# A change to a kernel

A Trainium2 kernel in Tile. Each change is traced through the code before it is run; then its result is given, and at the end why.

## The inputs

From the reference program:

~~~python
kernel_name = 'mk_adj_preln_d1_adj_768_a9e594'
def setup_inputs(seed: int = 0):
    np.random.seed(seed)
    _w = jnp.asarray
    def _rec_inputs():
        import jax
        import jax.numpy as jnp
        _gk = jax.random.key(seed)
        x = -0.0004039 + 1 * jax.random.normal(jax.random.fold_in(_gk, 1), (128, 64, 768), jnp.float32)
        _a = jax.random.bernoulli(jax.random.fold_in(_gk, 2), 0.0625, (128, 64, 64))
        _a = jnp.logical_or(_a, jnp.swapaxes(_a, -1, -2))
        _a = jnp.logical_or(_a, jnp.eye(64, dtype=bool))
        _af = _a.astype(jnp.float32)
        adj = _af
        return x, adj
    x, adj = _rec_inputs()
    def _L0_gnn_setup():
        import jax, jax.numpy as jnp
        import numpy as np
        B, S, H, L = (32, 512, 768, 2)
        def _layer_norm(z, a, b, eps=0.001):
            mu = jnp.mean(z, axis=-1, keepdims=True)
            sigma = jnp.std(z, axis=-1, keepdims=True, ddof=1)
            return (z - mu) / (sigma + eps) * a + b
        key = jax.random.key(seed)
        ks = jax.random.split(key, 6)
        hidden_state = jax.random.normal(ks[0], (B, S, H), dtype=jnp.float32)
        adjacency_matrix = (jax.random.uniform(ks[1], (B, S, S)) < 0.2).astype(jnp.float32)
        W_left = 0.05 * jax.random.normal(ks[2], (L, H, H), dtype=jnp.float32)
        W_right = 0.05 * jax.random.normal(ks[3], (L, H, H), dtype=jnp.float32)
        W_lin = 0.05 * jax.random.normal(ks[4], (L, H, H), dtype=jnp.float32)
        b_lin = jnp.zeros((L, H), dtype=jnp.float32)
        ln_a = jnp.ones((L, H), dtype=jnp.float32)
        ln_b = jnp.zeros((L, H), dtype=jnp.float32)
        return {'hidden_state': hidden_state, 'adjacency_matrix': adjacency_matrix, 'W_left': W_left, 'W_right': W_right, 'W_lin': W_lin, 'b_lin': b_lin, 'ln_a': ln_a, 'ln_b': ln_b}
    _L0_gnn_all = _L0_gnn_setup()
    _L0_gnn_in = {k: v for k, v in _L0_gnn_all.items() if k in ('W_left', 'W_right', 'W_lin', 'b_lin', 'ln_a', 'ln_b', )}
    del _L0_gnn_all
    return {
        "x": x,
        "adj": adj,
        "L0_gnn_W_left": _L0_gnn_in["W_left"],
        "L0_gnn_W_right": _L0_gnn_in["W_right"],
        "L0_gnn_W_lin": _L0_gnn_in["W_lin"],
        "L0_gnn_b_lin": _L0_gnn_in["b_lin"],
        "L0_gnn_ln_a": _L0_gnn_in["ln_a"],
        "L0_gnn_ln_b": _L0_gnn_in["ln_b"],
    }
~~~

## The kernel

This version passes the check below.

~~~python
import math
from collections import deque
from contextlib import ExitStack
import concourse.bass as bass
import concourse.tile as tile
from concourse import mybir
from concourse._compat import with_exitstack
from concourse.masks import make_identity
F32 = mybir.dt.float32
I32 = mybir.dt.int32
AF = mybir.ActivationFunctionType
ALU = mybir.AluOpType
@with_exitstack
def kernel_body(
    ctx: ExitStack,
    tc: tile.TileContext,
    x: bass.AP,
    adj2: bass.AP,
    w_left: bass.AP,
    w_right: bass.AP,
    w_lin: bass.AP,
    b_lin: bass.AP,
    ln_a: bass.AP,
    ln_b: bass.AP,
    out: bass.AP,
):
    nc = tc.nc
    B, S, H = x.shape
    L = w_lin.shape[0]
    P = 128
    C = H // P
    CH = C // 2
    HH = H // 2
    PAIR = P // S
    Q = 4
    T = Q * P
    TH = T // 2
    NB = B * S // T
    assert L == 2 and PAIR == 2 and C == 6 and HH <= 512
    EPS_IN, EPS_LN, EPS_ATT = 1e-5, 1e-3, 1e-10
    ISTEMPER = 1.0 / math.sqrt(H)
    const = ctx.enter_context(tc.tile_pool(name="const", bufs=1))
    wpool = ctx.enter_context(tc.tile_pool(name="weights", bufs=1))
    big = ctx.enter_context(tc.tile_pool(name="big", bufs=2))
    stat = ctx.enter_context(tc.tile_pool(name="stat", bufs=4))
    dram = ctx.enter_context(tc.tile_pool(name="dram", bufs=1, space=bass.MemoryType.DRAM))
    ps_st = ctx.enter_context(tc.tile_pool(name="ps_st", bufs=1, space=bass.MemoryType.PSUM))
    ps_aux = ctx.enter_context(tc.tile_pool(name="ps_aux", bufs=2, space=bass.MemoryType.PSUM))
    ctx.enter_context(tc.manual_schedule())
    NBB = T // S
    adj_t = adj2.rearrange("(n h s) j k i -> n h j s (k i)", h=PAIR, s=Q)
    queue = deque()
    def pump(n):
        for _ in range(min(n, len(queue))):
            queue.popleft()()
    def flush(keep=0):
        pump(len(queue) - keep)
    SRC = {"l": w_left, "r": w_right, "n": w_lin}
    W = {}
    def load_w(l, kind):
        v = SRC[kind][l].rearrange("(c p) o -> p c o", p=P)
        t = {}
        for s in ("A11", "A21", "A22", "A12", "S1", "S2", "S4"):
            t[s] = wpool.tile([P, CH, HH], F32, name=f"w_{kind}_{s}")
        for s in ("A11", "A21", "A22", "A12"):
            i, o = int(s[2]) - 1, int(s[1]) - 1
            nc.sync.dma_start(t[s], v[:, i * CH:(i + 1) * CH, o * HH:(o + 1) * HH])
        W[l, kind] = t
    def centre(l):
        t = W[l, "n"]
        for a, b in (("A11", "A21"), ("A12", "A22")):
            m = stat.tile([P, 2, CH], F32, name="wm", bufs=2)
            def means(a=a, b=b, m=m):
                nc.vector.reduce_sum(m[:, 0], t[a], axis=mybir.AxisListType.X)
                nc.vector.reduce_sum(m[:, 1], t[b], axis=mybir.AxisListType.X)
                nc.vector.tensor_add(m[:, 0], m[:, 0], m[:, 1])
                nc.vector.tensor_scalar_mul(m[:, 0], m[:, 0], 1.0 / H)
            queue.append(means)
            for s in (a, b):
                queue.append(lambda s=s, m=m: nc.gpsimd.tensor_sub(
                    t[s], t[s], m[:, 0].unsqueeze(2).to_broadcast([P, CH, HH])))
    def sums_w(l, kind, eng):
        t = W[l, kind]
        t["S3"] = t["A21"]
        for o, f, a, b in (("S1", "tensor_add", "S3", "A22"), ("S2", "tensor_sub", "S1", "A11"),
                           ("S3", "tensor_sub", "A11", "S3"), ("S4", "tensor_sub", "A12", "S2")):
            queue.append(lambda o=o, f=f, a=a, b=b: getattr(eng, f)(t[o], t[a], t[b]))
    ORDER = (("X", "A11", "B11"), ("Y", "S2", "T2"), ("Z", "S1", "T1"), ("V", "S3", "T3"),
             ("X", "A12", "B21"), ("Z", "S4", "B22"), ("V", "A22", "T4"))
    HT, TS = {}, {}
    def tokens_of(key):
        ht = HT[key]
        r = {f"B{i + 1}{t + 1}": ht[:, i * CH:(i + 1) * CH, t * TH:(t + 1) * TH]
             for i in range(2) for t in range(2)}
        r.update(TS.get(key, {}))
        return r
    def sums_t(key, eng=nc.gpsimd):
        ts = TS[key] = {}
        def sub(o, m, n):
            ts[o] = big.tile([P, CH, TH], F32, name="ts", bufs=6)
            b = tokens_of(key)
            eng.tensor_sub(b[o], b[m], b[n])
        for o, m, n in (("T1", "B12", "B11"), ("T2", "B22", "T1"), ("T3", "B22", "B12"), ("T4", "B21", "T2")):
            queue.append(lambda o=o, m=m, n=n: sub(o, m, n))
    def column(name, src):
        t = const.tile([P, C], F32, name=name)
        nc.sync.dma_start(t, src.rearrange("(c p) -> p c", p=P))
        return t
    KEPT = [[dram.tile([P, C, T], F32, name=f"h{l}_{u}") for u in range(NB)] for l in range(L)]
    ROWS = [dram.tile([NBB, S, H], F32, name=f"z_{u}") for u in range(NB)]
    ATT = [[dram.tile([P, Q, S], F32, name=f"att{l}_{u}") for u in range(NB)] for l in range(L)]
    ident = const.tile([P, P], F32, name="ident")
    make_identity(nc, ident)
    eps_in = const.tile([P, 1], F32, name="eps_in")
    nc.gpsimd.memset(eps_in, EPS_IN)
    floor = const.tile([P, 1], F32, name="floor")
    nc.gpsimd.memset(floor, 1e-30)
    diff = const.tile([P, S], I32, name="diff")
    tri = const.tile([P, 2, S], F32, name="tri")
    for h in range(PAIR):
        r = slice(h * S, (h + 1) * S)
        nc.gpsimd.iota(diff[r], pattern=[[-1, S]], base=0, channel_multiplier=1)
    nc.vector.tensor_scalar(tri[:, 0, :], diff, 0.0, None, op0=ALU.is_le)
    nc.vector.tensor_scalar(tri[:, 1, :], diff, 0.0, None, op0=ALU.is_gt)
    a_col, b_col = column("a_col", ln_a[0]), column("b_col", ln_b[0])
    def mean_var(mv, halves):
        st = stat.tile([P, 2, 6], F32, name="st")
        for n in range(2):
            nc.vector.bn_stats(st[:, n, :], halves[n])
        nc.vector.bn_aggr(mv, st)
    XR = {}
    def load_rows(l, u, pool):
        XR[l, u] = []
        for g in range(2):
            t = pool.tile([P, 2, H], F32, name="x", bufs=2)
            for a in range(4):
                i = 4 * g + a
                src = x[u * NBB + i] if l == 0 else ROWS[u][i]
                nc.sync.dma_start(t[a * 32:(a + 1) * 32], src.rearrange("(k j) h -> j k h", k=2))
            XR[l, u].extend([t[:, 0, :], t[:, 1, :]])
    def load_h(which, l, u):
        ht = HT[which, l, u] = big.tile([P, C, T], F32, name="ht")
        nc.sync.dma_start(ht, KEPT[l][u])
    def affine(which, l, u):
        for c in range(C if l else 0):
            queue.append(lambda c=c: nc.scalar.activation(
                HT[which, l, u][:, c, :], HT[which, l, u][:, c, :], AF.Relu,
                bias=b_col[:, c:c + 1], scale=a_col[:, c:c + 1]))
    def transpose_rows(l, u, pool):
        key, xr = (1, l, u), XR[l, u]
        if l == 0:
            mv = stat.tile([P, Q, 2], F32, name="mv0", bufs=2)
            sd = stat.tile([P, Q], F32, name="sd0", bufs=2)
            rs = stat.tile([P, Q], F32, name="rs0", bufs=2)
            nb = stat.tile([P, Q], F32, name="nb0", bufs=2)
            def scale(q0, q1):
                nc.scalar.activation(sd[:, q0:q1], mv[:, q0:q1, 1], AF.Sqrt, bias=eps_in)
                nc.vector.reciprocal(rs[:, q0:q1], sd[:, q0:q1])
                nc.vector.scalar_tensor_tensor(nb[:, q0:q1], mv[:, q0:q1, 0], -1.0, rs[:, q0:q1],
                                               op0=ALU.mult, op1=ALU.mult)
            def norm(q):
                nc.scalar.activation(xr[q], xr[q], AF.Relu, bias=nb[:, q:q + 1], scale=rs[:, q:q + 1])
            for q in range(Q):
                queue.append(lambda q=q: mean_var(mv[:, q, :], [xr[q][:, :HH], xr[q][:, HH:]]))
                if u == 0:
                    queue.append(lambda q=q: scale(q, q + 1))
                    queue.append(lambda q=q: norm(q))
            if u:
                queue.append(lambda: scale(0, Q))
                for q in range(Q):
                    queue.append(lambda q=q: norm(q))
        if (l, u) == (0, 0):
            ht = HT[key] = big.tile([P, C, T], F32, name="ht")
            def turn(c0):
                p = ps_aux.tile([P, 2, T], F32, name="aux")
                for c in range(2):
                    for q in range(Q):
                        nc.tensor.transpose(p[:, c, q * P:(q + 1) * P],
                                            xr[q][:, (c0 + c) * P:(c0 + c + 1) * P], ident)
                for c in range(2):
                    nc.scalar.copy(ht[:, c0 + c, :].rearrange("p (a q j) -> p q a j", a=4, q=Q),
                                   p[:, c].rearrange("p (q a j) -> p q a j", a=4, q=Q))
            for c in range(0, C, 2):
                queue.append(lambda c=c: turn(c))
            queue.append(lambda: nc.sync.dma_start(KEPT[l][u], ht))
            return
        xb = pool.tile([P, H // 32, Q, 32], F32, name="n" if pool is big else "xb", bufs=2 if pool is big else 1)
        def store():
            to = KEPT[l][u].rearrange("(b i) c t -> i c b t", b=4)
            for a in range(4):
                nc.sync.dma_start(to[:, :, :, a * P:(a + 1) * P],
                                  xb[a * 32:(a + 1) * 32].rearrange("i (c b) q j -> i c b (q j)", b=4))
        for q in range(Q):
            queue.append(lambda q=q: nc.vector.transpose(
                xb[:, :, q, :], xr[q].rearrange("p (b j) -> p b j", j=32)))
        queue.append(store)
        queue.append(lambda: load_h(1, l, u))
        queue.extend([lambda: None] * 4)
        affine(1, l, u)
    def pass_one(l, aside):
        with tc.tile_pool(name=f"one{l}", bufs=2, reuse_waits="tile") as sp:
            ADJ, WM = {}, {}
            def load(u):
                if (l, u) not in XR:
                    load_rows(l, u, sp)
                ADJ[u] = sp.tile([P, Q, 2, S], F32, name="adj")
                for h in range(PAIR):
                    nc.sync.dma_start(ADJ[u][h * S:(h + 1) * S].rearrange("p s k i -> p s (k i)"), adj_t[u, h])
            def masks(u):
                WM[u] = sp.tile([P, Q, 2, S], F32, name="wm")
                for k in range(2):
                    t = tri[:, k].unsqueeze(1).to_broadcast([P, Q, S])
                    nc.gpsimd.tensor_tensor(WM[u][:, :, k], ADJ[u][:, :, 1 - k], t, op=ALU.mult)
            def prepare(u, eng=nc.gpsimd):
                if (1, l, u) not in TS:
                    transpose_rows(l, u, sp)
                    sums_t((1, l, u), eng)
                queue.append(lambda: masks(u))
            M = {}
            def project(u, k, g, between=None):
                b, w = tokens_of((1, l, u)), W[l, "lr"[k]]
                bank = {}
                for i, (at, a, t) in enumerate(ORDER):
                    new = at not in bank
                    if new:
                        bank[at] = ps_st.tile([P, 512], F32, name=at)
                    p = bank[at][:, :TH]
                    for c in range(CH):
                        nc.tensor.matmul(p, w[a][:, c, g * P:(g + 1) * P], b[t][:, c, :],
                                         start=(new and c == 0), stop=(c == CH - 1),
                                         skip_group_check=True)
                    if i == 2 and k == 0 and g == 0:
                        M[u] = [big.tile([P, CH, T // S, 2, S], F32, name="n") for _ in range(2)]
                    if i >= 3:
                        half, first = ((1, 4), (0, 0), (0, 4), (1, 0))[i - 3]
                        to = M[u][half][:, g, first:first + 4, k, :]
                        pb = p.rearrange("p (b s) -> p b s", s=S)
                    if i == 0:
                        s1 = sp.tile([P, TH], F32, name="s1", bufs=1)
                        nc.scalar.copy(s1, p)
                    elif i == 1:
                        u2 = sp.tile([P, TH], F32, name="u2", bufs=1)
                        nc.vector.tensor_add(u2, p, s1)
                    elif i == 2:
                        u4 = sp.tile([P, TH], F32, name="u4", bufs=1)
                        nc.vector.tensor_add(u4, p, u2)
                    elif i == 4:
                        nc.scalar.copy(to, pb)
                    else:
                        nc.vector.tensor_add(to, pb, (u4 if i == 3 else u2).rearrange("p (b s) -> p b s", s=S))
                    if i == 1 and between:
                        between()
                    pump(1)
            def scores(u):
                ht, m = HT[1, l, u], M[u]
                p = ps_aux.tile([P, 2, T], F32, name="aux")[:, 0].rearrange("p (q m) -> p q m", q=Q)
                for q in range(Q):
                    for c in range(C):
                        for h in range(PAIR):
                            b = q * PAIR + h
                            nc.tensor.matmul(p[h * S:(h + 1) * S, q, :], ht[:, c, b * S:(b + 1) * S],
                                             m[c // CH][:, c % CH, b].rearrange("p k j -> p (k j)"),
                                             start=(c == 0), stop=(c == C - 1))
                wm, adj = WM[u], ADJ[u]
                def chain():
                    um = sp.tile([P, Q, 2, S], F32, name="um", bufs=1)
                    nc.vector.tensor_tensor(um.rearrange("p q k j -> p (q k j)"), p.rearrange("p q m -> p (q m)"),
                                            wm.rearrange("p q k j -> p (q k j)"), op=ALU.mult)
                    yield
                    v = sp.tile([P, Q, S], F32, name="v", bufs=1)
                    nc.vector.tensor_add(v, um[:, :, 0], um[:, :, 1])
                    yield
                    nc.scalar.activation(v, v, AF.Exp, scale=ISTEMPER)
                    yield
                    nc.vector.tensor_mul(v, v, adj[:, :, 1, :])
                    s = stat.tile([P, Q], F32, name="s", bufs=2)
                    nc.vector.reduce_sum(s, v, axis=mybir.AxisListType.X)
                    yield
                    nc.vector.tensor_scalar_add(s, s, EPS_ATT)
                    nc.vector.reciprocal(s, s)
                    nc.vector.tensor_tensor(v, v, s.unsqueeze(2).to_broadcast([P, Q, S]), op=ALU.mult)
                    yield
                    at = sp.tile([P, 2, Q, 32], F32, name="at", bufs=1)
                    nc.vector.transpose(at.rearrange("p g q i -> p q g i"),
                                        v.rearrange("p q (g j) -> p q g j", g=2))
                    to = ATT[l][u].rearrange("(b g j) q (h i) -> b h g j q i", b=2, g=2, h=2)
                    for a in range(4):
                        for g in range(2):
                            nc.sync.dma_start(to[a // 2, a % 2, g], at[a * 32:(a + 1) * 32, g])
                it = chain()
                for _ in range(6):
                    queue.append(lambda: next(it, None))
            for u in range(NB):
                if u == 0:
                    load(0)
                    if l == 0:
                        load_w(0, "l")
                        prepare(0, nc.vector)
                        flush(keep=5)
                        tokens = [queue.popleft() for _ in range(5)]
                        sums_w(0, "l", nc.vector)
                        sums = [queue.popleft() for _ in range(4)]
                        queue.extend(sums[:2] + tokens[:2] + [sums[2], tokens[2], sums[3], tokens[3], tokens[4]])
                        load_w(0, "r")
                        sums_w(0, "r", nc.gpsimd)
                    else:
                        prepare(0)
                    flush()
                    load(1)
                for g in range(CH):
                    project(u, 0, g, (lambda: scores(u - 1)) if u and g == 0 else None)
                    if g == 0:
                        if u and u + 1 < NB:
                            load(u + 1)
                        if u + 1 < NB:
                            prepare(u + 1)
                        else:
                            load_h(2, l, 0)
                            queue.extend([lambda: None] * 4)
                            affine(2, l, 0)
                            sums_t((2, l, 0))
                        if u in aside:
                            aside[u]()
                for g in range(CH):
                    project(u, 1, g)
                flush()
            scores(NB - 1)
            flush()
    def pass_two(l, aside):
        last = l == L - 1
        with tc.tile_pool(name=f"two{l}", bufs=2, reuse_waits="tile") as sp:
            rows = {}
            def row(name, src, n0=0, n1=H):
                t = sp.tile([P, n1 - n0], F32, name=name, bufs=1)
                nc.sync.dma_start(t, bass.AP(tensor=src.tensor, offset=src.offset + n0, ap=[[0, P], [1, n1 - n0]]))
                rows[name] = t
            row("b1", b_lin[l], 0, HH)
            row("b2", b_lin[l], HH, H)
            bm = stat.tile([P, 2], F32, name="bm", bufs=1)
            nc.vector.reduce_sum(bm[:, 0:1], rows["b1"], axis=mybir.AxisListType.X)
            nc.vector.reduce_sum(bm[:, 1:2], rows["b2"], axis=mybir.AxisListType.X)
            nc.vector.tensor_add(bm[:, 0:1], bm[:, 0:1], bm[:, 1:2])
            nc.vector.tensor_scalar_mul(bm[:, 0:1], bm[:, 0:1], -1.0 / H)
            nc.gpsimd.tensor_sub(rows["b2"], rows["b2"], rows["b1"])
            nc.vector.tensor_scalar_add(rows["b1"], rows["b1"], bm[:, 0:1])
            if last:
                row("a", ln_a[l])
                row("b", ln_b[l])
            AT, HL = {}, {}
            def load(u):
                if (2, l, u) not in HT:
                    load_h(2, l, u)
                AT[u] = sp.tile([P, Q, S], F32, name="at", bufs=3)
                nc.sync.dma_start(AT[u], ATT[l][u])
            def context(u, r):
                hl, at = HL[u], AT[u]
                lo, hi = slice(0, S), slice(S, P)
                cx = [ps_aux.tile([P, 2, T], F32, name="aux") for _ in range(2)]
                for n in range(2):
                    for (j, k, i) in ((lo, 0, lo), (hi, 0, hi), (lo, 1, hi), (hi, 1, lo)):
                        q = r + 2 * k
                        m = n if j == lo else 1 - n
                        nc.tensor.matmul(cx[k][i, m, :HH], at[j, q, :], hl[j, q, m * HH:(m + 1) * HH],
                                         start=True, stop=True)
                return [c[:, :, :HH] for c in cx]
            def batch(r, k, h):
                return 4 * (h if k == 0 else 1 - h) + r + 2 * k
            def finish(u, r):
                cx = context(u, r)
                zs = [sp.tile([P, H], F32, name="z", bufs=2 if last else 4) for _ in range(2)]
                xs = []
                if last:
                    for k in range(2):
                        xr = sp.tile([P, H], F32, name="xr", bufs=2)
                        for h in range(PAIR):
                            nc.sync.dma_start(xr[h * S:(h + 1) * S], x[u * NBB + batch(r, k, h)])
                        xs.append(xr)
                two = "p (n d) -> p n d"
                ss = stat.tile([P, 2], F32, name="ss")
                sd = stat.tile([P, 2], F32, name="sd1")
                rs = stat.tile([P, 2], F32, name="rs1")
                for k in range(2):
                    nc.scalar.activation(zs[k].rearrange(two, n=2), cx[k], AF.Square, accum_out=ss[:, k:k + 1])
                nc.scalar.activation(sd, ss, AF.Sqrt, bias=floor, scale=1.0 / (H - 1.0))
                nc.vector.tensor_scalar_add(rs, sd, EPS_LN)
                nc.vector.reciprocal(rs, rs)
                if last:
                    def scaled(k):
                        nc.vector.scalar_tensor_tensor(
                            zs[k].rearrange(two, n=2), cx[k], rs[:, k:k + 1],
                            rows["a"].rearrange(two, n=2), op0=ALU.mult, op1=ALU.mult)
                        nc.gpsimd.tensor_add(zs[k], zs[k], rows["b"])
                    def done(k):
                        nc.vector.scalar_tensor_tensor(xs[k], zs[k], 0.0, xs[k], op0=ALU.max, op1=ALU.add)
                        for h in range(PAIR):
                            nc.sync.dma_start(out[u * NBB + batch(r, k, h)], xs[k][h * S:(h + 1) * S])
                    queue.append(lambda: scaled(0))
                    queue.append(lambda: scaled(1))
                    queue.append(lambda: None)
                    queue.append(lambda: done(0))
                    queue.append(lambda: done(1))
                    return
                def scaled(k):
                    nc.scalar.activation(zs[k].rearrange(two, n=2), cx[k], AF.Copy, scale=rs[:, k:k + 1])
                    for h in range(PAIR):
                        nc.sync.dma_start(ROWS[u][batch(r, k, h)], zs[k][h * S:(h + 1) * S])
                queue.append(lambda: scaled(0))
                queue.append(lambda: scaled(1))
            def linear(u, r, before, aside):
                b, w = tokens_of((2, l, u)), W[l, "n"]
                if r == 0:
                    HL[u] = big.tile([P, Q, H], F32, name="n")
                hl = HL[u]
                bank = {}
                for i, (at, a, t) in enumerate(ORDER):
                    new = at not in bank
                    if new:
                        bank[at] = ps_st.tile([P, 512], F32, name=at)
                    p = bank[at][:, :HH]
                    for c in range(CH):
                        nc.tensor.matmul(p, b[t][:, c, r * P:(r + 1) * P], w[a][:, c, :],
                                         start=(new and c == 0), stop=(c == CH - 1),
                                         skip_group_check=True)
                    if i == 0:
                        s1 = sp.tile([P, HH], F32, name="s1", bufs=1)
                        nc.vector.tensor_add(s1, p, rows["b1"])
                    elif i == 1:
                        u2 = sp.tile([P, HH], F32, name="u2", bufs=1)
                        nc.vector.tensor_add(u2, p, s1)
                        u2b = sp.tile([P, HH], F32, name="u2b", bufs=1)
                        nc.gpsimd.tensor_add(u2b, u2, rows["b2"])
                    elif i == 2:
                        u4 = sp.tile([P, HH], F32, name="u4", bufs=1)
                        nc.vector.tensor_add(u4, p, u2b)
                    elif i == 3:
                        nc.vector.tensor_add(hl[:, 2 + r, HH:], p, u4)
                    elif i == 4:
                        nc.vector.tensor_add(hl[:, r, :HH], p, rows["b1"])
                    elif i == 5:
                        nc.vector.tensor_add(hl[:, 2 + r, :HH], p, u2)
                    else:
                        nc.vector.tensor_add(hl[:, r, HH:], p, u2b)
                    if i == 0 and before:
                        before()
                    elif i:
                        pump(1)
                    if aside:
                        aside.popleft()()
            load(0)
            for u in range(NB):
                for r in range(2):
                    before = None
                    if u or r:
                        before = lambda: finish(*((u, 0) if r else (u - 1, 1)))
                    kept = list(queue)
                    queue.clear()
                    beside = deque()
                    nxt = (2, l, u + 1) if u + 1 < NB else None if last else (1, 1, 0)
                    if r == 0:
                        if u + 1 < NB:
                            load(u + 1)
                            affine(*nxt)
                        elif nxt:
                            load_rows(1, 0, sp)
                            transpose_rows(1, 0, big)
                        if u + 1 < NB:
                            queue.extendleft([lambda: None] * (7 - len(queue)))
                        if u in aside:
                            loaded = aside[u]()
                    else:
                        if nxt:
                            sums_t(nxt)
                        if u in aside:
                            loaded()
                    beside.extend(queue)
                    queue.clear()
                    queue.extend(kept)
                    linear(u, r, before, beside)
                    while beside:
                        beside.popleft()()
            finish(NB - 1, 1)
            flush()
    def one_aside(l):
        def begin():
            load_w(l, "n")
            centre(l)
            sums_w(l, "n", nc.gpsimd)
        return begin
    def two_aside(kind):
        def begin():
            load_w(1, kind)
            return lambda: sums_w(1, kind, nc.gpsimd)
        return begin
    pass_one(0, {1: one_aside(0)})
    pass_two(0, {1: two_aside("l"), 2: two_aside("r")})
    pass_one(1, {1: one_aside(1)})
    pass_two(1, {})
def kernel(x, adj, L0_gnn_W_left, L0_gnn_W_right, L0_gnn_W_lin, L0_gnn_b_lin, L0_gnn_ln_a, L0_gnn_ln_b):
    import numpy as np
    import concourse.bacc as bacc
    from concourse.bass_utils import run_bass_kernel_spmd
    x, adj = np.asarray(x), np.asarray(adj)
    given = {
        "x": x,
        "adj2": np.stack([adj.transpose(0, 2, 1), adj], axis=2),
        "w_left": np.asarray(L0_gnn_W_left).transpose(0, 2, 1),
        "w_right": np.asarray(L0_gnn_W_right).transpose(0, 2, 1),
        "w_lin": np.asarray(L0_gnn_W_lin).transpose(0, 2, 1),
        "b_lin": np.asarray(L0_gnn_b_lin),
        "ln_a": np.asarray(L0_gnn_ln_a),
        "ln_b": np.asarray(L0_gnn_ln_b),
    }
    nc = bacc.Bacc("TRN2", target_bir_lowering=False, num_devices=1)
    arrays, args = {}, []
    for name, a in given.items():
        arrays[f"in_{name}_dram"] = a = np.ascontiguousarray(a)
        args.append(nc.dram_tensor(f"in_{name}_dram", a.shape, mybir.dt.from_np(a.dtype), kind="ExternalInput").ap())
    args.append(nc.dram_tensor("out_0_dram", x.shape, F32, kind="ExternalOutput").ap())
    with tile.TileContext(nc) as tc:
        kernel_body(tc, *args)
    r = run_bass_kernel_spmd(nc, [arrays], core_ids=[0])
    return r.results[0]["out_0_dram"]
~~~

## The check

Each version is built for the chip and then run in the instruction-level simulator with its race detector on. The run must end, and the outputs must be finite and agree with the reference within bounds. A version can fail by a data race, a semaphore race, a deadlock, NaN or inf, wrong values, a read of memory that it has not written, or a refusal by the build. The simulator fills memory that was never written with NaN and refuses most reads of bytes that still belong to an earlier tile. Tile gives a tile its slot at its first write; tiles of one tag take their slots in the order in which the code first writes them, while other ready work may be reordered; a deadlock over slots is found when the kernel is built.

## Change 1, to the kernel above

~~~diff
--- before.py
+++ after.py
@@ -141,11 +141,13 @@
     def load_h(which, l, u):
         ht = HT[which, l, u] = big.tile([P, C, T], F32, name="ht")
         nc.sync.dma_start(ht, KEPT[l][u])
-    def affine(which, l, u):
-        for c in range(C if l else 0):
-            queue.append(lambda c=c: nc.scalar.activation(
-                HT[which, l, u][:, c, :], HT[which, l, u][:, c, :], AF.Relu,
-                bias=b_col[:, c:c + 1], scale=a_col[:, c:c + 1]))
+    def affine(which, l, u, step=1):
+        def part(c0):
+            for c in range(c0, c0 + step):
+                ht = HT[which, l, u][:, c, :]
+                nc.scalar.activation(ht, ht, AF.Relu, bias=b_col[:, c:c + 1], scale=a_col[:, c:c + 1])
+        for c in range(0, C if l else 0, step):
+            queue.append(lambda c=c: part(c))
     def transpose_rows(l, u, pool):
         key, xr = (1, l, u), XR[l, u]
         if l == 0:
@@ -184,7 +186,7 @@
                 queue.append(lambda c=c: turn(c))
             queue.append(lambda: nc.sync.dma_start(KEPT[l][u], ht))
             return
-        xb = pool.tile([P, H // 32, Q, 32], F32, name="n" if pool is big else "xb", bufs=2 if pool is big else 1)
+        xb = pool.tile([P, H // 32, Q, 32], F32, name="xb", bufs=1)
         def store():
             to = KEPT[l][u].rearrange("(b i) c t -> i c b t", b=4)
             for a in range(4):
@@ -194,15 +196,10 @@
             queue.append(lambda q=q: nc.vector.transpose(
                 xb[:, :, q, :], xr[q].rearrange("p (b j) -> p b j", j=32)))
         queue.append(store)
-        queue.append(lambda: load_h(1, l, u))
-        queue.extend([lambda: None] * 4)
-        affine(1, l, u)
     def pass_one(l, aside):
         with tc.tile_pool(name=f"one{l}", bufs=2, reuse_waits="tile") as sp:
-            ADJ, WM = {}, {}
-            def load(u):
-                if (l, u) not in XR:
-                    load_rows(l, u, sp)
+            ADJ, WM, CHAIN = {}, {}, {}
+            def load_adj(u):
                 ADJ[u] = sp.tile([P, Q, 2, S], F32, name="adj")
                 for h in range(PAIR):
                     nc.sync.dma_start(ADJ[u][h * S:(h + 1) * S].rearrange("p s k i -> p s (k i)"), adj_t[u, h])
@@ -211,11 +208,19 @@
                 for k in range(2):
                     t = tri[:, k].unsqueeze(1).to_broadcast([P, Q, S])
                     nc.gpsimd.tensor_tensor(WM[u][:, :, k], ADJ[u][:, :, 1 - k], t, op=ALU.mult)
-            def prepare(u, eng=nc.gpsimd):
-                if (1, l, u) not in TS:
-                    transpose_rows(l, u, sp)
-                    sums_t((1, l, u), eng)
+            def softmax(u):
+                return [lambda: next(CHAIN[u], None)] * 6
+            def prepare(u):
+                transpose_rows(l, u, sp)
+                queue.append(lambda: load_h(1, l, u))
+                if u + 1 < NB:
+                    queue.append(lambda: load_rows(l, u + 1, sp))
+                queue.extend(softmax(u - 2) if u > 1 else [lambda: None] * 6)
+                queue.append(lambda: load_adj(u))
+                queue.extend([lambda: None] * 6)
+                affine(1, l, u)
                 queue.append(lambda: masks(u))
+                sums_t((1, l, u))
             M = {}
             def project(u, k, g, between=None):
                 b, w = tokens_of((1, l, u)), W[l, "lr"[k]]
@@ -287,65 +292,71 @@
                     for a in range(4):
                         for g in range(2):
                             nc.sync.dma_start(to[a // 2, a % 2, g], at[a * 32:(a + 1) * 32, g])
-                it = chain()
-                for _ in range(6):
-                    queue.append(lambda: next(it, None))
+                CHAIN[u] = chain()
+            if (l, 0) not in XR:
+                load_rows(l, 0, sp)
+            load_adj(0)
+            if l == 0:
+                load_w(0, "l")
+                transpose_rows(0, 0, sp)
+                flush()
+                sums_t((1, 0, 0), nc.vector)
+                tokens = [queue.popleft() for _ in range(4)]
+                sums_w(0, "l", nc.vector)
+                sums = [queue.popleft() for _ in range(4)]
+                queue.extend(sums[:2] + tokens[:2] + [sums[2], tokens[2], sums[3], tokens[3]])
+                load_w(0, "r")
+                sums_w(0, "r", nc.gpsimd)
+            queue.append(lambda: masks(0))
+            flush()
+            load_rows(l, 1, sp)
             for u in range(NB):
                 if u == 0:
-                    load(0)
-                    if l == 0:
-                        load_w(0, "l")
-                        prepare(0, nc.vector)
-                        flush(keep=5)
-                        tokens = [queue.popleft() for _ in range(5)]
-                        sums_w(0, "l", nc.vector)
-                        sums = [queue.popleft() for _ in range(4)]
-                        queue.extend(sums[:2] + tokens[:2] + [sums[2], tokens[2], sums[3], tokens[3], tokens[4]])
-                        load_w(0, "r")
-                        sums_w(0, "r", nc.gpsimd)
-                    else:
-                        prepare(0)
-                    flush()
-                    load(1)
-                for g in range(CH):
-                    project(u, 0, g, (lambda: scores(u - 1)) if u and g == 0 else None)
-                    if g == 0:
-                        if u and u + 1 < NB:
-                            load(u + 1)
-                        if u + 1 < NB:
-                            prepare(u + 1)
-                        else:
-                            load_h(2, l, 0)
-                            queue.extend([lambda: None] * 4)
-                            affine(2, l, 0)
-                            sums_t((2, l, 0))
-                        if u in aside:
+                    queue.extend([lambda: None] * 7)
+                if u + 1 < NB:
+                    prepare(u + 1)
+                else:
+                    queue.extend([lambda: None] * 6)
+                    queue.append(lambda: load_h(2, l, 0))
+                    queue.extend(softmax(u - 1) + [lambda: None] * 4)
+                    affine(2, l, 0)
+                    sums_t((2, l, 0))
+                late = [queue.pop() for _ in range(2)][::-1]
+                for k in range(2):
+                    for g in range(CH):
+                        project(u, k, g, (lambda: scores(u - 1)) if u and k == g == 0 else None)
+                        if k == g == 0 and u in aside:
                             aside[u]()
-                for g in range(CH):
-                    project(u, 1, g)
+                        if k == 1 and g == CH - 2:
+                            flush()
+                            queue.extend([lambda: None] * 3 + late)
                 flush()
             scores(NB - 1)
+            queue.extend(softmax(NB - 1))
             flush()
+    rows = {}
+    def row(name, src, n0, n1, pool):
+        t = rows[name] = pool.tile([P, n1 - n0], F32, name=name, bufs=1)
+        nc.sync.dma_start(t, bass.AP(tensor=src.tensor, offset=src.offset + n0, ap=[[0, P], [1, n1 - n0]]))
+    def bias(l):
+        row("b1", b_lin[l], 0, HH, big)
+        row("b2", b_lin[l], HH, H, big)
+        b1, b2 = rows["b1"], rows["b2"]
+        bm = stat.tile([P, 2], F32, name="bm", bufs=1)
+        def centred():
+            nc.vector.reduce_sum(bm[:, 0:1], b1, axis=mybir.AxisListType.X)
+            nc.vector.reduce_sum(bm[:, 1:2], b2, axis=mybir.AxisListType.X)
+            nc.vector.tensor_add(bm[:, 0:1], bm[:, 0:1], bm[:, 1:2])
+            nc.vector.tensor_scalar_mul(bm[:, 0:1], bm[:, 0:1], -1.0 / H)
+            nc.gpsimd.tensor_sub(b2, b2, b1)
+            nc.vector.tensor_scalar_add(b1, b1, bm[:, 0:1])
+        queue.append(centred)
     def pass_two(l, aside):
         last = l == L - 1
         with tc.tile_pool(name=f"two{l}", bufs=2, reuse_waits="tile") as sp:
-            rows = {}
-            def row(name, src, n0=0, n1=H):
-                t = sp.tile([P, n1 - n0], F32, name=name, bufs=1)
-                nc.sync.dma_start(t, bass.AP(tensor=src.tensor, offset=src.offset + n0, ap=[[0, P], [1, n1 - n0]]))
-                rows[name] = t
-            row("b1", b_lin[l], 0, HH)
-            row("b2", b_lin[l], HH, H)
-            bm = stat.tile([P, 2], F32, name="bm", bufs=1)
-            nc.vector.reduce_sum(bm[:, 0:1], rows["b1"], axis=mybir.AxisListType.X)
-            nc.vector.reduce_sum(bm[:, 1:2], rows["b2"], axis=mybir.AxisListType.X)
-            nc.vector.tensor_add(bm[:, 0:1], bm[:, 0:1], bm[:, 1:2])
-            nc.vector.tensor_scalar_mul(bm[:, 0:1], bm[:, 0:1], -1.0 / H)
-            nc.gpsimd.tensor_sub(rows["b2"], rows["b2"], rows["b1"])
-            nc.vector.tensor_scalar_add(rows["b1"], rows["b1"], bm[:, 0:1])
             if last:
-                row("a", ln_a[l])
-                row("b", ln_b[l])
+                row("a", ln_a[l], 0, H, sp)
+                row("b", ln_b[l], 0, H, sp)
             AT, HL = {}, {}
             def load(u):
                 if (2, l, u) not in HT:
@@ -367,7 +378,7 @@
                 return 4 * (h if k == 0 else 1 - h) + r + 2 * k
             def finish(u, r):
                 cx = context(u, r)
-                zs = [sp.tile([P, H], F32, name="z", bufs=2 if last else 4) for _ in range(2)]
+                zs = [sp.tile([P, H], F32, name="z", bufs=2) for _ in range(2)]
                 xs = []
                 if last:
                     for k in range(2):
@@ -455,21 +466,29 @@
                     kept = list(queue)
                     queue.clear()
                     beside = deque()
-                    nxt = (2, l, u + 1) if u + 1 < NB else None if last else (1, 1, 0)
+                    nop = [lambda: None]
+                    turn = not last and u >= NB - 2
                     if r == 0:
                         if u + 1 < NB:
                             load(u + 1)
-                            affine(*nxt)
-                        elif nxt:
-                            load_rows(1, 0, sp)
-                            transpose_rows(1, 0, big)
-                        if u + 1 < NB:
-                            queue.extendleft([lambda: None] * (7 - len(queue)))
+                            queue.extend(nop * 3)
+                            affine(2, l, u + 1, 2)
+                            if turn:
+                                load_rows(1, 0, sp)
+                        elif turn:
+                            queue.append(lambda: load_h(1, 1, 0))
+                            queue.extend(nop * 4)
+                            affine(1, 1, 0, 3)
+                        queue.extend(nop * (7 - len(queue)))
                         if u in aside:
                             loaded = aside[u]()
                     else:
-                        if nxt:
-                            sums_t(nxt)
+                        if u + 1 < NB:
+                            sums_t((2, l, u + 1))
+                            if turn:
+                                transpose_rows(1, 0, sp)
+                        elif turn:
+                            sums_t((1, 1, 0))
                         if u in aside:
                             loaded()
                     beside.extend(queue)
@@ -483,6 +502,7 @@
     def one_aside(l):
         def begin():
             load_w(l, "n")
+            bias(l)
             centre(l)
             sums_w(l, "n", nc.gpsimd)
         return begin
~~~

### Trace

1. Hunks in order.
   - `affine` gets `step`.
   - `xb` moves from `big` tag `n` to the caller's pool, tag `xb`, one buffer.
   - `load_h`, the pads and `affine` leave `transpose_rows`.
   - `load` becomes `load_adj`. `prepare` now queues `load_h`, the next `load_rows`, `softmax(u - 2)`, `load_adj`, `affine`, `masks` and `sums_t`.
   - `scores` stores `CHAIN[u]` instead of queueing it.
   - The start and loop of `pass_one` are rewritten, with `late` holding two token sums.
   - `b1`, `b2` and their centring move to `bias(l)` in `big`.
   - `z` in layer 0 drops from 4 buffers to 2.
   - The layer change moves to units NB-2 and NB-1.
   - `one_aside` calls `bias`.

2. Constants: T = 512, NB = 128*64/512 = 16, CH = 3. One `project` pumps 7 items, so a unit pumps 42.

3. Is `XR[l, u+1]` present when `prepare(u+1)` calls `transpose_rows`? `load_rows(l, 1, sp)` runs before the loop. `prepare(1)` queues `load_rows(l, 2, sp)`, which runs by the end of unit 0, before `prepare(2)`. `prepare(15)` queues none, and unit 15 calls no `prepare`. Present on every trip.

4. Tag `x`, two buffers, both taken per load. In layer 0 the queue is 4 statistics, 1 scale, 4 norms, 4 transposes and the store (14), then `load_h` (15) and `load_rows` (16). In layer 1 it is 5, then 6 and 7. The vector transposes, last readers of the rows, come earlier either way. At the start, `flush()` issues the `turn` reads of unit 0 before `load_rows(l, 1, sp)`. The new tiles therefore wait only for instructions already written.

5. Tag `ht`, two buffers. At unit u, `load_h(1, l, u+1)` reuses the slot of unit u-1, still read by `scores(u - 1)`. Does the load come first in layer 1, where it is item 6? `between` runs at i == 1 ahead of that step's pump; item 6 pops at i == 5. In unit 15 `load_h(2, l, 0)` is item 7, popped at i == 6. In unit 0, seven no-ops precede. The read is written before the reuse each time.

6. Does `softmax` reach a missing chain? In unit 1, `prepare(2)` queues `softmax(0)`; `CHAIN[0]` is set at i == 1 of the first project, and the items sit at 17 (layer 0) or 8 (layer 1), both later projects. In unit 15 `softmax(14)` starts at item 8, the second project. The chain has five yields, so six `next` calls finish it. The last unit gets `queue.extend(softmax(NB - 1))` after `scores(NB - 1)`. Every chain is run out before the next one's first step, so `um`, `v` and `at` with one buffer are safe.

7. Tags `adj` and `wm`, two buffers. `load_adj(u+1)` takes the slot of u-1 and is queued after the six steps of `softmax(u-1)`, whose fourth step reads `adj[:, :, 1, :]`. `masks(u+1)` follows, after `wm` of u-1 was read in the first step. The load also precedes `masks` of the same unit, so that read finds its bytes.

8. Tag `ts`, six buffers, four per unit: T3 and T4 of the next unit reuse T1 and T2 of the current one. `late` pops T4, T3 and reverses them. After project (1, 1) comes `flush()`, then three no-ops and `late`. In project (1, 2) they pop at i == 3 and 4; the last matmuls on T2 and T1 are at i == 1 and 2. T1 and T2 of the next unit reuse T3 and T4 of the unit before the current one, finished. Could `late` take `one_aside` items instead? It is popped before `aside[u]()`, so the tail is T3, T4.

9. Score bank: `p` in `aux` is now read around the second or third project instead of at once. `ps_aux` has two buffers of two banks, and in the loop only `scores` uses it, once a unit; `ps_st` holds the other four banks. Tile orders matmul writes and the vector read, so the delay creates no overlap.

10. Bias: `bias(l)` loads `b1`, `b2` in unit 1 of `pass_one(l)`; `centred` is flushed there, well before `linear` reads `rows["b1"]`. The layer 1 load follows all of `pass_two(0)`, so one buffer suffices. `rows` is not rebound in `pass_two`; `a` and `b` are filled at its start when `last`.

11. Layer change. At u = 14, r = 0, `load_rows(1, 0, sp)` reads `ROWS[0]`, stored by the `finish` calls of unit 0 much earlier. At r = 1, beside holds four sums, four transposes and the store; the loop `while beside` drains what `linear` leaves. At u = 15, r = 0, `load_h(1, 1, 0)` follows the store of `KEPT[1][0]`, and its slot is that of unit 14, whose `linear` is written. Two `affine` parts of 3 cover the 6 columns. At r = 1 the sums pop at i = 0..3: T3 at i == 2 after the last T1 matmul, T4 at i == 3 after T2's. `pass_one(1)` then finds `XR`, `HT` and `TS` for unit 0, and makes its own adjacency and masks.

12. `z` with two buffers: the stores in `scaled(0)` and `scaled(1)` pop at i = 1 and 2 of the same `linear`; the next `finish` comes in the next `linear`. Its writes wait for stores already issued.

13. Space, bytes per partition. Weights 21*4608 = 96768. `big`: `ht` 24576, `ts` 18432, `n` 24576, `b1`/`b2` 3072, total 70656. `const` about 1408, `stat` about 1056. Base 169888. `pass_one`: x 12288, adj 4096, wm 4096, xb 12288, s1/u2/u4 3072, um 2048, v 1024, at 1024 = 39936. `pass_two(0)`: at 3072, z 6144, s1/u2/u2b/u4 6144, x 12288, xb 12288 = 39936. Layer 1: 27648. The peak is 209824 against 224 KiB less 16 KiB of scratch, about 208 KiB, which the Trainium skill's SBUF page gives as usable. It fits by about 3,000.

14. Operands: `affine` is the same ScalarE operation on SBUF, vector transposes and GpSimd ops touch SBUF only, and the first token sums on VectorE read SBUF slices. PSUM is still read by VectorE and ScalarE, which that memory's page allows.

15. Weighing: no fault was found. The riskiest new accesses are the `late` sums into slots of the running unit, closed by `queue.extend([lambda: None] * 3 + late)` against the order of T1 and T2 in `ORDER`. The thin space margin is the remaining doubt. The forecast is a pass.

Verdict before the run: it passes the check (chance of passing: 85 in 100).

### Result

The version passed the check. It also gave the right result on a Trainium2 chip.

## Why change 1 passed

A near version deadlocked:

~~~text
DeadlockException: Deadlock detected!
Tile Z_8687 (needed by I-8688, InstMatmult from kernel.py::234) is waiting for a slot of tag 'Z' (without tag= or offset=, a tile's tag is its name) of pool 'ps_st' (bufs=1); all of that tag's slots are held by Z_8632.
Tile ts_8630 (needed by I-8631, InstTensorTensor from kernel.py::102) is waiting for a slot of tag 'ts' (without tag= or offset=, a tile's tag is its name) of pool 'big' (bufs=6); all of that tag's slots are held by ts_8302, ts_8316, ts_8324, ts_8608, ts_8614, ts_8622.
If the tiles on a line above must be live at the same time, raise bufs= for their tag or give some of them another tag.
[cut]
~~~

From that version to this one:

~~~diff
--- before.py
+++ after.py
@@ -220,6 +220,6 @@
                 queue.extend([lambda: None] * 6)
                 affine(1, l, u)
+                queue.append(lambda: masks(u))
                 sums_t((1, l, u))
-                queue.append(lambda: masks(u))
             M = {}
             def project(u, k, g, between=None):
@@ -322,4 +322,5 @@
                     affine(2, l, 0)
                     sums_t((2, l, 0))
+                late = [queue.pop() for _ in range(2)][::-1]
                 for k in range(2):
                     for g in range(CH):
@@ -327,4 +328,7 @@
                         if k == g == 0 and u in aside:
                             aside[u]()
+                        if k == 1 and g == CH - 2:
+                            flush()
+                            queue.extend([lambda: None] * 3 + late)
                 flush()
             scores(NB - 1)
~~~

The easiest place to break was the token sums. With six `ts` slots and four per unit, the next unit's last two sums need slots that the running unit still reads in project (1, 2): T2 at i == 1, T1 at i == 2.

The near version had no `late`. By count, in layer 1, unit 1, its T4 popped at i == 1 of project (1, 1). That matches `ts_8630` just before `Z_8632`. Its GpSimd subtraction waits for T1's slot, freed only by the Z matmuls of project (1, 2), where `Z_8687` waits for `Z_8632`.

The message does not say why `Z_8632` stays held. Likely `centred`, popped at i == 3: VectorE's `tensor_scalar_add(b1, b1, ...)` waits for GpSimd's `tensor_sub(b2, b2, b1)`, queued behind T4. The VectorE read of `Z_8632` at i == 5 comes after it.

Here `late = [queue.pop() for _ in range(2)][::-1]` takes T3 and T4 out, with `masks` queued earlier so that the sums are the tail. `flush()` issues the rest, then `[lambda: None] * 3 + late` puts them at i == 3 and 4, after both last reads. The rule, from the code and the message: a sum that needs a slot must not stand on GpSimd ahead of work on which that slot's release depends.

The trace in hindsight. Step 8 decided it: it placed the `late` sums at i == 3 and 4, after T2's and T1's last matmuls, and step 15 named them the riskiest access. Its sentence "T3 and T4 of the next unit reuse T1 and T2" holds for the two slots together, but the near version did not pair them in that order: T2 is read last at i == 1, T1 at i == 2, and the held list fits T3 in T2's slot and T4 waiting for T1's. The closure stands either way.

Step 10 checked the bytes of `centred` but not its VectorE wait on GpSimd, the likely other half of the near version's cycle. Recounted, the pumps (42 a unit), queue positions and 209824 bytes agree with the code; the build settles the doubt over space in step 15.

To carry over. When queued work takes slots that the running unit still reads, count the pump step of each first write against the last read of the slot it needs. Then check whether another engine waits on work queued behind that write before it frees what the last read needs.
